# A change to a kernel

A Trainium2 kernel in raw Bass. Each change is traced through the code before it is run; then its result is given, and at the end why.

## The inputs

From the reference program:

~~~python
kernel_name = 'mk_cond_seq_d2_seqx_r4_6b415d'
~~~

The reference program's inputs, by name, type and shape:

~~~text
x: float32 [32, 64, 256]
cond_256: float32 [32, 64]
L0_cond_norm_w: float32 [256, 64]
L0_cond_up_w: float32 [2048, 256]
L0_cond_down_w: float32 [256, 1024]
L1_cond_Wd: float32 [128, 256]
L1_cond_bd: float32 [128]
L1_cond_Wu: float32 [256, 128]
L1_cond_bu: float32 [256]
L1_cond_Wdd: float32 [32768, 64]
L1_cond_bdd: float32 [32768]
L1_cond_Wdu: float32 [32768, 64]
L1_cond_bdu: float32 [32768]
~~~

## The kernel

This version passes the check below.

~~~python
import concourse.bass as bass
from concourse import mybir
from contextlib import ExitStack
def build_program(nc, x, cond, norm_w, up_w, down_w, Wd, bd, Wu, bu, Wdd, bdd, Wdu, bdu, out):
    fp32, fp32r, bf16, i32 = mybir.dt.float32, mybir.dt.float32r, mybir.dt.bfloat16, mybir.dt.int32
    ALU, ACT, AX = mybir.AluOpType, mybir.ActivationFunctionType, mybir.AxisListType
    P = 128
    B, L, D = x.shape
    H = cond.shape[1]
    F = down_w.shape[1]
    N = Wd.shape[0]
    T = B * L // P
    BT = P // L
    KD = D // P
    KF = F // P
    FC = 512
    CH = F // FC
    G = P // 32
    HH = H // 32
    ND = N // T
    NU = D // T
    EPS, DELTA_SCALE, QMAX = 1e-6, 0.1, 127.0
    ROUND = 1.5 * 2.0 ** 23
    assert (P, B, L, D, H, F, N) == (128, 32, 64, 256, 64, 1024, 128)
    x_rows = x.rearrange("(t a) l d -> (a l) t d", a=BT)
    out_rows = out.rearrange("(t a) l d -> (a l) t d", a=BT)
    wdd_v = Wdd.rearrange("(c q p r) h -> c p q (r h)", q=ND // G, p=P, r=D // 32)
    wdu_v = Wdu.rearrange("(c q p r) h -> c p q (r h)", q=NU // G, p=P, r=N // 32)
    ctx = ExitStack()
    with ctx:
        def sb(name, shape, dt=fp32):
            return ctx.enter_context(nc.sbuf_tensor(name, shape, dt))
        def pb(name, shape, dt=fp32):
            return ctx.enter_context(nc.psum_tensor(name, shape, dt))
        def sem(name):
            return ctx.enter_context(nc.semaphore(name))
        ident = sb("ident", [P, P])
        ident16 = sb("ident16", [P, P], bf16)
        ones = sb("ones", [P, P])
        x_sb = sb("x_sb", [P, T * D])
        x1b = x_sb
        x1T = sb("x1T", [P, T * KD * P])
        upT_hi = sb("upT_hi", [P, KD, 2 * F], fp32r)
        upT_lo = sb("upT_lo", [P, KD, 2 * F], fp32r)
        wqT = sb("wqT", [P, KF, D], bf16)
        WdT = sb("WdT", [P, KD, B, N])
        WuT = sb("WuT", [P, B, D])
        base_d = sb("base_d", [P, KD, N])
        base_u = sb("base_u", [P, D])
        nat_d = sb("nat_d", [P, 2, ND * D * H // P])
        nat_u = sb("nat_u", [P, 2, NU * N * H // P])
        tr_d = sb("tr_d", [P, HH, ND // G, D])
        tr_u = sb("tr_u", [P, HH, NU // G, N])
        cdiag = sb("cdiag", [P, HH, G, B])
        cond4 = sb("cond4", [P, H])
        cond4T = sb("cond4T", [P, HH, B])
        cT = sb("cT", [H, B])
        normT = sb("normT", [H, D])
        norm_sb = sb("norm_sb", [P, KD, H])
        scaleT = sb("scaleT", [P, KD, B])
        bd_sb = sb("bd_sb", [P, 1])
        bu_sb = sb("bu_sb", [P, D])
        sumsq = sb("sumsq", [P, T])
        var = sb("var", [P, T])
        nhvar = sb("nhvar", [P, T])
        rms = sb("rms", [P, T])
        newton = sb("newton", [P, T])
        first_gelu = sb("first_gelu", [P, 1])
        wabs = sb("wabs", [P, 1])
        wmean = sb("wmean", [P, 1])
        wscale = sb("wscale", [P, 1])
        xr = [sb(f"xr{u}", [P, D]) for u in range(2)]
        hT32 = sb("hT32", [P, KD, P])
        hT_hi = [sb(f"hT_hi{u}", [P, KD, P], fp32r) for u in range(2)]
        hT_lo = [sb(f"hT_lo{u}", [P, KD, P], fp32r) for u in range(2)]
        gel = sb("gel", [P, CH, FC])
        hid = sb("hid", [P, F])
        hidr = sb("hidr", [P, F])
        q16 = [sb(f"q16_{u}", [P, F], bf16) for u in range(2)]
        qT = [sb(f"qT{u}", [P, KF, P], bf16) for u in range(2)]
        amax = sb("amax", [P, 1])
        step = [sb(f"step{u}", [P, 1]) for u in range(2)]
        istep = sb("istep", [P, 1])
        ystep = [sb(f"ystep{u}", [P, 1]) for u in range(2)]
        x1 = [sb(f"x1_{u}", [P, D]) for u in range(2)]
        dnc = [sb(f"dnc{u}", [P, N]) for u in range(2)]
        dn = [sb(f"dn{u}", [P, P]) for u in range(2)]
        down_nat = sb("down_nat", [P, KD, F])
        down16 = sb("down16", [P, KD, F], bf16)
        junk = sb("junk", [P, D], bf16)
        wd_nat = hidr[:, 0:D]
        bdd_nat = hidr[:, D:2 * D]
        wu_nat = hidr[:, 2 * D:3 * D].rearrange("p (k n) -> p k n", n=N)
        bdu_nat = hidr[:, 3 * D:4 * D].rearrange("p (k n) -> p k n", n=N)
        up_nat = x1T[:, :].rearrange("p (k d) -> p k d", d=D)
        val_ps = [pb(f"val_ps{c}", [P, FC]) for c in range(CH)]
        gate_ps = [pb(f"gate_ps{c}", [P, FC]) for c in range(CH)]
        w_ps = pb("w_ps", [P, 512])
        y_ps = pb("y_ps", [P, 512])
        t_ps = pb("t_ps", [P, 512])
        gen_ps = pb("gen_ps", [P, 512])
        scale_ps = y_ps[:, 384:384 + KD * B].rearrange("p (k b) -> p k b", b=B)
        wqT_ps = [ps[:, :].bitcast(bf16).rearrange("p (k m) -> p k m", m=P) for ps in (y_ps, w_ps)]
        base_ps = y_ps
        up_T_ps = [val_ps[1], gate_ps[1], val_ps[0], gen_ps,
                   val_ps[1], gate_ps[1], w_ps, t_ps]
        dn_ps = [val_ps[0], gate_ps[0]]
        up_ps = [val_ps[1], gate_ps[1]]
        dnT_ps = gen_ps
        s_cond_in = sem("s_cond_in")
        s_norm_in = sem("s_norm_in")
        s_bias_in = sem("s_bias_in")
        s_base_in = sem("s_base_in")
        s_x_in = [sem(f"s_x_in{g}") for g in range(3)]
        s_up_in = [sem(f"s_up_in{k}") for k in range(2)]
        s_down_in = sem("s_down_in")
        s_wdd_in = [sem(f"s_wdd_in{u}") for u in range(2)]
        s_wdu_in = [sem(f"s_wdu_in{u}") for u in range(2)]
        s_ident = sem("s_ident")
        s_pool = sem("s_pool")
        s_dve = sem("s_dve")
        s_cn_T = sem("s_cn_T")
        s_cn_sb = sem("s_cn_sb")
        s_scale_ps = sem("s_scale_ps")
        s_scale = sem("s_scale")
        s_sumsq = sem("s_sumsq")
        s_var = sem("s_var")
        s_guess = sem("s_guess")
        s_newton = sem("s_newton")
        s_rms = sem("s_rms")
        s_upT_ps = sem("s_upT_ps")
        s_upT_hi = sem("s_upT_hi")
        s_upT_lo = sem("s_upT_lo")
        s_wabs = sem("s_wabs")
        s_wsum = sem("s_wsum")
        s_wscale = sem("s_wscale")
        s_wsteps = sem("s_wsteps")
        s_ternary = sem("s_ternary")
        s_down16 = sem("s_down16")
        s_wqT_ps = sem("s_wqT_ps")
        s_wqT = sem("s_wqT")
        s_base = sem("s_base")
        s_baseT_ps = sem("s_baseT_ps")
        s_baseT = sem("s_baseT")
        s_cdiag = sem("s_cdiag")
        s_xr = sem("s_xr")
        s_xT_ps = sem("s_xT_ps")
        s_hT32 = sem("s_hT32")
        s_hT_hi = sem("s_hT_hi")
        s_hT_lo = sem("s_hT_lo")
        s_u = sem("s_u")
        s_gel = sem("s_gel")
        s_hid = sem("s_hid")
        s_amax = sem("s_amax")
        s_step = sem("s_step")
        s_istep = sem("s_istep")
        s_ystep = sem("s_ystep")
        s_hidr = sem("s_hidr")
        s_q = sem("s_q")
        s_qT = [sem(f"s_qT{u}") for u in range(2)]
        s_y = sem("s_y")
        s_x1 = sem("s_x1")
        s_x1b = sem("s_x1b")
        s_x1T_ps = sem("s_x1T_ps")
        s_x1T = sem("s_x1T")
        s_tr_d = sem("s_tr_d")
        s_tr_u = sem("s_tr_u")
        s_gd_ps = sem("s_gd_ps")
        s_gu_ps = sem("s_gu_ps")
        s_gd = sem("s_gd")
        s_gu = sem("s_gu")
        s_dn_ps = sem("s_dn_ps")
        s_dnc = sem("s_dnc")
        s_dnT_ps = sem("s_dnT_ps")
        s_dn = sem("s_dn")
        s_up_ps = sem("s_up_ps")
        s_fin = sem("s_fin")
        s_out = sem("s_out")
        NEWTON = 3
        UPG = 4
        UPN = 2 * F // P * KD // UPG
        XG = [0, 2, 4, T]
        LAG = 5
        block = ctx.enter_context(nc.Block())
        def early(t, n):
            return isinstance(t, int) and t < n
        def over_tiles(engine, tile):
            for t in range(2):
                tile(t, t)
            with engine.Fori(2, T - 3, 2) as i:
                for u in range(2):
                    tile(i + u, u)
            for t in range(T - 2, T):
                tile(t, t % 2)
        def has_chunk(c):
            return not (isinstance(c, int) and c >= T)
        def has_next(t):
            return not (isinstance(t, int) and t + 1 == T)
        def up_block(k):
            return ((1 - k // 2 % 2) * 2 + k // 4) * UPG, k % KD
        @block.sync
        def _(sp):
            def load_d(c, u):
                if not early(c, 2):
                    sp.wait_ge(s_tr_d, c - 1)
                sp.dma_start(nat_d[:, u, :].rearrange("p (q m) -> p q m", q=ND // G),
                             wdd_v[c]).then_inc(s_wdd_in[u], 16)
            def load_u(c, u):
                if not early(c, 2):
                    sp.wait_ge(s_tr_u, c - 1)
                sp.dma_start(nat_u[:, u, :].rearrange("p (q m) -> p q m", q=NU // G),
                             wdu_v[c]).then_inc(s_wdu_in[u], 16)
            x_v = x_sb[:, :].rearrange("p (t d) -> p t d", d=D)
            up_v = up_w.rearrange("(g c j p) d -> c p g j d", p=P, c=CH, j=UPG)
            up_nat_v = up_nat.rearrange("p (g c j) d -> p c g j d", c=CH, j=UPG)
            def load_x(g):
                sp.dma_start(x_v[:, XG[g]:XG[g + 1], :], x_rows[:, XG[g]:XG[g + 1], :]).then_inc(s_x_in[g], 16)
            load_x(0)
            sp.dma_start(norm_sb[:, :, :], norm_w.rearrange("(k p) h -> p k h", p=P)).then_inc(s_norm_in, 16)
            for g in range(2):
                sp.dma_start(up_nat_v[:, 0, g], up_v[0][:, g]).then_inc(s_up_in[0], 16)
            load_d(0, 0)
            load_u(0, 0)
            for g in range(2):
                sp.dma_start(up_nat_v[:, 1, g], up_v[1][:, g]).then_inc(s_up_in[1], 16)
            sp.dma_start(wd_nat[:, :], Wd).then_inc(s_base_in, 16)
            sp.dma_start(bdd_nat[:, :], bdd.rearrange("(n d) -> n d", d=D)).then_inc(s_base_in, 16)
            sp.dma_start(wu_nat[:, :, :], Wu.rearrange("(k p) n -> p k n", p=P)).then_inc(s_base_in, 16)
            sp.dma_start(bdu_nat[:, :, :], bdu.rearrange("(k p n) -> p k n", p=P, n=N)).then_inc(s_base_in, 16)
            load_x(1)
            load_d(1, 1)
            sp.dma_start(down_nat[:, :, :], down_w.rearrange("(k p) f -> p k f", p=P)).then_inc(s_down_in, 16)
            load_u(1, 1)
            load_x(2)
            sp.dma_start(bd_sb[:, :], bd[:, None]).then_inc(s_bias_in, 16)
            sp.dma_start(bu_sb[:, :], bu[None, :].to_broadcast((P, D))).then_inc(s_bias_in, 16)
            def transpose_q(t, u):
                sp.wait_ge(s_down_in, 16)
                sp.wait_ge(s_q, t + 1)
                sp.dma_start_transpose(qT[u][:, :, :], q16[u][:, :]).then_inc(s_qT[u], 16)
            def tile(t, u):
                if not early(t, 1):
                    transpose_q(t - 1, 1 - u)
                if has_chunk(t + 2):
                    load_d(t + 2, u)
                    load_u(t + 2, u)
            over_tiles(sp, tile)
            transpose_q(T - 1, 1)
            for t in range(T):
                sp.wait_ge(s_fin, t + 1)
                sp.dma_start(out_rows[:, t, :], x1b[:, t * D:t * D + D]).then_inc(s_out, 16)
            sp.wait_ge(s_out, 16 * T)
        @block.gpsimd
        def _(pool):
            nc.gpsimd.memset(ones[:, :], 1.0).then_inc(s_pool, 1)
            nc.gpsimd.memset(cdiag[:, :, :, :], 0.0).then_inc(s_cdiag, 1)
            pool.wait_ge(s_pool, 1)
            nc.gpsimd.affine_select(out=ident[:, :], in_=ones[:, :], compare_op=ALU.is_equal, fill=0.0,
                                    base=0, pattern=[[-1, P]], channel_multiplier=1).then_inc(s_ident, 1)
            pool.wait_ge(s_ident, 1)
            nc.gpsimd.tensor_copy(ident16[:, :], ident[:, :]).then_inc(s_ident, 1)
            def normalise(t, u):
                pool.wait_ge(s_rms, sum(not early(t, g) for g in XG[:-1]))
                if not early(t, 2):
                    pool.wait_ge(s_xT_ps, t - 1)
                nc.gpsimd.tensor_tensor(xr[u][:, :], x_sb[:, bass.ds(t * D, D)],
                                        rms[:, bass.ds(t, 1)].to_broadcast((P, D)), ALU.mult).then_inc(s_xr, 1)
            def add_bu(t, u):
                pool.wait_ge(s_bias_in, 16 * 2)
                pool.wait_ge(s_x1, t + 1)
                nc.gpsimd.tensor_tensor(x1b[:, bass.ds(t * D, D)], x1[u][:, :], bu_sb[:, :],
                                        ALU.add).then_inc(s_x1b, 1)
            def tile(t, u):
                if not (isinstance(t, int) and t + 2 >= T):
                    normalise(t + 2, u)
                if not early(t, 2):
                    add_bu(t - 2, u)
                if early(t, 1):
                    pool.wait_ge(s_wscale, 1)
                    nc.gpsimd.tensor_scalar(down_nat[:, :, :], down_nat[:, :, :], wscale[:, :], ROUND,
                                            ALU.mult, ALU.add).then_inc(s_wsteps, 1)
                elif early(t, 2):
                    refine_rms(2)
            def refine_rms(group):
                cut = slice(XG[group], XG[group + 1])
                v, y, z = nhvar[:, cut], rms[:, cut], newton[:, cut]
                pool.wait_ge(s_guess, group + 1)
                base = (group - 1) * (4 * NEWTON - 1)
                for n in range(NEWTON):
                    nc.gpsimd.tensor_tensor(z, y, y, ALU.mult).then_inc(s_newton, 1)
                    pool.wait_ge(s_newton, base + 4 * n + 1)
                    nc.gpsimd.tensor_tensor(z, z, v, ALU.mult).then_inc(s_newton, 1)
                    pool.wait_ge(s_newton, base + 4 * n + 2)
                    nc.gpsimd.tensor_scalar(z, z, 1.5, None, ALU.add).then_inc(s_newton, 1)
                    pool.wait_ge(s_newton, base + 4 * n + 3)
                    nc.gpsimd.tensor_tensor(y, y, z, ALU.mult).then_inc(s_rms if n == NEWTON - 1 else s_newton, 1)
                    if n < NEWTON - 1:
                        pool.wait_ge(s_newton, base + 4 * n + 4)
            for t in range(2):
                normalise(t, t)
            refine_rms(1)
            over_tiles(pool, tile)
            for t in range(T - 2, T):
                add_bu(t, t % 2)
        @block.scalar
        def _(act):
            act.dma_start(cond4[:, :], cond[None, :, :].to_broadcast((G, B, H))).then_inc(s_cond_in, 16)
            act.wait_ge(s_pool, 1)
            nc.scalar.activation(first_gelu[:, :], ones[:, 0:1], ACT.Gelu)
            def square_sums(first, last):
                act.wait_ge(s_x_in[sum(first >= g for g in XG[1:])], 16)
                for t in range(first, last):
                    if t:
                        act.wait_ge(s_sumsq, t)
                    nc.scalar.activation(junk[:, :], x_sb[:, t * D:t * D + D], ACT.Square,
                                         accum_out=sumsq[:, t:t + 1]).then_inc(s_sumsq, 1)
            def variance(group):
                cut = slice(XG[group], XG[group + 1])
                act.wait_ge(s_sumsq, XG[group + 1])
                nc.scalar.activation(var[:, cut], sumsq[:, cut], ACT.Copy, scale=1.0 / D, bias=EPS)
                nc.scalar.activation(nhvar[:, cut], sumsq[:, cut], ACT.Copy, scale=-0.5 / D,
                                     bias=-0.5 * EPS).then_inc(s_var, 1)
            def hT_high(t, u):
                act.wait_ge(s_hT32, t + 1)
                if not early(t, 2):
                    act.wait_ge(s_u, CH * (t - 1))
                nc.scalar.activation(hT_hi[u][:, :, :], hT32[:, :, :], ACT.Copy).then_inc(s_hT_hi, 1)
            def gelu(t, c):
                act.wait_ge(s_u, CH * t + c + 1)
                if not early(t, 1):
                    act.wait_ge(s_hid, CH * (t - 1) + c + 1)
                nc.scalar.activation(gel[:, c, :], gate_ps[c][:, :], ACT.Gelu).then_inc(s_gel, 1)
            def copy_x1T(t):
                act.wait_ge(s_x1T_ps, t + 1)
                nc.scalar.activation(x1T[:, bass.ds(t * KD * P, KD * P)], y_ps[:, 0:KD * P],
                                     ACT.Copy).then_inc(s_x1T, 1)
            def quantise(t):
                act.wait_ge(s_istep, t + 1)
                if not early(t, 1):
                    act.wait_ge(s_q, t)
                nc.scalar.activation(hidr[:, :], hid[:, :], ACT.Copy, scale=istep[:, :],
                                     bias=ROUND).then_inc(s_hidr, 1)
            def high_part(k):
                act.wait_ge(s_upT_ps, k + 1)
                blk, kd = up_block(k)
                nc.scalar.activation(upT_hi[:, kd, blk * P:(blk + UPG) * P], up_T_ps[k][:, :],
                                     ACT.Copy).then_inc(s_upT_hi, 1)
            def tile(t, u):
                if early(t, 1):
                    for k in range(UPN // 2, UPN):
                        high_part(k)
                gelu(t, 0)
                if early(t, 2) and not early(t, 1):
                    act.wait_ge(s_ternary, 1)
                    nc.scalar.activation(down16[:, :, :], down_nat[:, :, :], ACT.Copy,
                                         bias=-ROUND).then_inc(s_down16, 1)
                if early(t, 1):
                    act.wait_ge(s_baseT_ps, 1)
                    nc.scalar.activation(base_d[:, :, :].rearrange("p k n -> p (k n)"), base_ps[:, 0:KD * N], ACT.Copy)
                    nc.scalar.activation(base_u[:, :], base_ps[:, KD * N:KD * N + D], ACT.Copy).then_inc(s_baseT, 1)
                    square_sums(XG[1], XG[2])
                    variance(1)
                if not early(t, 2):
                    copy_x1T(t - 2)
                if has_next(t):
                    hT_high(t + 1, 1 - u)
                if early(t, 1):
                    act.wait_ge(s_down_in, 16)
                    nc.scalar.activation(down16[:, :, :], down_nat[:, :, :], ACT.Abs,
                                         accum_out=wabs[:, :]).then_inc(s_wabs, 1)
                if early(t, 2) and not early(t, 1):
                    for k in range(KD):
                        act.wait_ge(s_wqT_ps, k + 1)
                        nc.scalar.activation(wqT[:, :, k * P:(k + 1) * P], wqT_ps[k],
                                             ACT.Copy).then_inc(s_wqT, 1)
                gelu(t, 1)
                if early(t, 2) and not early(t, 1):
                    square_sums(XG[2] + 4, XG[2] + 8)
                if has_next(t):
                    quantise(t)
                if early(t, 1):
                    square_sums(XG[2], XG[2] + 4)
                elif early(t, 2):
                    square_sums(XG[2] + 8, T)
                    variance(2)
            square_sums(0, XG[1])
            variance(0)
            act.wait_ge(s_scale_ps, 1)
            nc.scalar.activation(scaleT[:, :, :], scale_ps, ACT.Copy, bias=1.0).then_inc(s_scale, 1)
            for k in range(UPN // 2):
                high_part(k)
                if k == 0:
                    hT_high(0, 0)
            over_tiles(act, tile)
            def copy_dn(t, u):
                act.wait_ge(s_dn_ps, t + 1)
                if not early(t, 2):
                    act.wait_ge(s_dnT_ps, t - 1)
                nc.scalar.activation(dnc[u][:, :], dn_ps[u][:, 0:N], ACT.Copy).then_inc(s_dnc, 1)
            def relu(t, u):
                act.wait_ge(s_dnT_ps, t + 1)
                if not early(t, 2):
                    act.wait_ge(s_up_ps, t - 1)
                nc.scalar.activation(dn[u][:, :], dnT_ps[:, 0:P], ACT.Relu, bias=bd_sb[:, :]).then_inc(s_dn, 1)
            act.wait_ge(s_bias_in, 16 * 2)
            head = LAG + 3
            for t in range(head):
                copy_dn(t, t % 2)
                if t:
                    relu(t - 1, 1 - t % 2)
                if t == 1:
                    quantise(T - 1)
                if t == 2:
                    copy_x1T(T - 2)
                if t == LAG + 2:
                    copy_x1T(T - 1)
            with act.Fori(head, T - 1, 2) as i:
                for u in range(2):
                    copy_dn(i + u, u)
                    relu(i + u - 1, 1 - u)
            relu(T - 1, 1)
        @block.vector
        def _(dve):
            chain = [0]
            def link(ins):
                chain[0] += 1
                ins.then_inc(s_dve, 1)
                dve.wait_ge(s_dve, chain[0])
            def guess_rms(group):
                dve.wait_ge(s_var, group + 1)
                cut = slice(XG[group], XG[group + 1])
                nc.vector.tensor_scalar(rms[:, cut].bitcast(i32), var[:, cut].bitcast(i32), -0.5, float(0x5f3759df),
                                        ALU.mult, ALU.add).then_inc(s_guess, 1)
            def refine_rms():
                cut = slice(0, XG[1])
                v, y, z = nhvar[:, cut], rms[:, cut], newton[:, cut]
                dve.wait_ge(s_guess, 1)
                for n in range(NEWTON):
                    link(nc.vector.tensor_tensor(z, y, y, ALU.mult))
                    link(nc.vector.tensor_tensor(z, z, v, ALU.mult))
                    last_step = nc.vector.scalar_tensor_tensor(y, z, 1.5, y, ALU.add, ALU.mult)
                    if n < NEWTON - 1:
                        link(last_step)
                last_step.then_inc(s_rms, 1)
            def hT_scale(t):
                dve.wait_ge(s_xT_ps, t + 1)
                if not early(t, 1):
                    dve.wait_ge(s_hT_hi, t)
                    dve.wait_ge(s_hT_lo, t)
                nc.vector.tensor_tensor(
                    hT32[:, :, :].rearrange("p k (a l) -> p k a l", a=BT),
                    t_ps[:, 0:KD * P].rearrange("p (k a l) -> p k a l", k=KD, a=BT),
                    scaleT[:, :, bass.ds(t * BT, BT)].unsqueeze(3).to_broadcast((P, KD, BT, L)),
                    ALU.mult).then_inc(s_hT32, 1)
            def hT_low(t, u):
                dve.wait_ge(s_hT_hi, t + 1)
                if not early(t, 2):
                    dve.wait_ge(s_u, CH * (t - 1))
                nc.vector.tensor_tensor(hT_lo[u][:, :, :], hT32[:, :, :], hT_hi[u][:, :, :].bitcast(fp32),
                                        ALU.subtract).then_inc(s_hT_lo, 1)
            def transpose_d(c, u, loads):
                dve.wait_ge(s_wdd_in[u], 16 * loads)
                if not early(c, 1):
                    dve.wait_ge(s_gd_ps, c)
                for k in range(HH):
                    src = nat_d[:, u, :].rearrange("p (q r k h) -> p k q r h", k=HH, h=32, q=ND // G)
                    dst = tr_d[:, k, :, :].rearrange("p q (l r) -> p q r l", l=32)
                    last = nc.vector.transpose(dst, src[:, k])
                last.then_inc(s_tr_d, 1)
            def transpose_u(c, u, loads):
                dve.wait_ge(s_wdu_in[u], 16 * loads)
                if not early(c, 1):
                    dve.wait_ge(s_gu_ps, c)
                for k in range(HH):
                    src = nat_u[:, u, :].rearrange("p (q r k h) -> p k q r h", k=HH, h=32, q=NU // G)
                    dst = tr_u[:, k, :, :].rearrange("p q (l r) -> p q r l", l=32)
                    last = nc.vector.transpose(dst, src[:, k])
                last.then_inc(s_tr_u, 1)
            def weights_d(c):
                dve.wait_ge(s_gd_ps, c + 1)
                nc.vector.tensor_tensor(
                    WdT[:, :, :, bass.ds(c * ND, ND)].rearrange("p k b n -> p k n b"),
                    gen_ps[:, :].rearrange("p (k n b) -> p k n b", k=KD, b=B),
                    base_d[:, :, bass.ds(c * ND, ND)].unsqueeze(3).to_broadcast((P, KD, ND, B)),
                    ALU.add).then_inc(s_gd, 1)
            def weights_u(c):
                dve.wait_ge(s_gu_ps, c + 1)
                nc.vector.tensor_tensor(
                    WuT[:, :, bass.ds(c * NU, NU)].rearrange("p b d -> p d b"),
                    gen_ps[:, :].rearrange("p (d b) -> p d b", b=B),
                    base_u[:, bass.ds(c * NU, NU)].unsqueeze(2).to_broadcast((P, NU, B)),
                    ALU.add).then_inc(s_gu, 1)
            def hidden(t, c):
                dve.wait_ge(s_gel, CH * t + c + 1)
                if c == 0 and not early(t, 1):
                    dve.wait_ge(s_hidr, t)
                nc.vector.tensor_tensor(hid[:, c * FC:c * FC + FC], val_ps[c][:, :], gel[:, c, :],
                                        ALU.mult).then_inc(s_hid, 1)
            def residual(t, u):
                nc.vector.tensor_tensor(ystep[u][:, :], step[u][:, :], wmean[:, :], ALU.mult).then_inc(s_ystep, 1)
                dve.wait_ge(s_ystep, t + 1)
                dve.wait_ge(s_y, t + 1)
                if not early(t, 2):
                    dve.wait_ge(s_x1T_ps, t - 1)
                    dve.wait_ge(s_x1b, t - 1)
                nc.vector.scalar_tensor_tensor(x1[u][:, :], y_ps[:, 0:D], ystep[u][:, :],
                                               x_sb[:, bass.ds(t * D, D)], ALU.mult, ALU.add).then_inc(s_x1, 1)
            def low_part(k):
                dve.wait_ge(s_upT_hi, k + 1)
                blk, kd = up_block(k)
                nc.vector.tensor_tensor(upT_lo[:, kd, blk * P:(blk + UPG) * P], up_T_ps[k][:, :],
                                        upT_hi[:, kd, blk * P:(blk + UPG) * P].bitcast(fp32),
                                        ALU.subtract).then_inc(s_upT_lo, 1)
            dve.wait_ge(s_cond_in, 16)
            link(nc.vector.transpose(cond4T[:, :, :], cond4[:, :].rearrange("p (k h) -> p k h", h=32)))
            dve.wait_ge(s_cdiag, 1)
            for g in range(G):
                q = slice(32 * g, 32 * g + 32)
                nc.vector.tensor_scalar(cdiag[q, :, g, :], cond4T[q, :, :], DELTA_SCALE, None,
                                        ALU.mult).then_inc(s_cdiag, 1)
            dve.wait_ge(s_cn_T, 1)
            nc.vector.tensor_copy(cT[:, :], y_ps[0:H, 0:B])
            nc.vector.tensor_copy(normT[:, :], y_ps[0:H, P:P + D]).then_inc(s_cn_sb, 1)
            guess_rms(0)
            refine_rms()
            dve.wait_ge(s_scale, 1)
            hT_scale(0)
            low_part(0)
            hT_low(0, 0)
            low_part(1)
            low_part(2)
            low_part(3)
            transpose_d(0, 0, 1)
            transpose_u(0, 0, 1)
            dve.wait_ge(s_base_in, 16 * 4)
            nc.vector.scalar_tensor_tensor(wd_nat, bdd_nat, DELTA_SCALE, wd_nat, ALU.mult, ALU.add)
            nc.vector.scalar_tensor_tensor(wu_nat, bdu_nat, DELTA_SCALE, wu_nat, ALU.mult, ALU.add).then_inc(s_base, 1)
            for k in range(UPN // 2, UPN):
                low_part(k)
            def quantised(t, u):
                dve.wait_ge(s_hidr, t + 1)
                if not early(t, 2):
                    dve.wait_ge(s_qT[u], 16 * (t // 2))
                nc.vector.tensor_scalar(q16[u][:, :], hidr[:, :], -ROUND, QMAX, ALU.add,
                                        ALU.min).then_inc(s_q, 1)
            def tile(t, u):
                hidden(t, 0)
                if early(t, 1):
                    dve.wait_ge(s_baseT, 1)
                weights_d(t)
                if has_next(t):
                    hT_scale(t + 1)
                    hT_low(t + 1, 1 - u)
                    if early(t, 1):
                        guess_rms(1)
                    transpose_d(t + 1, 1 - u, (t + 1) // 2 + 1)
                hidden(t, 1)
                if early(t, 1):
                    dve.wait_ge(s_wsum, 1)
                    link(nc.vector.tensor_scalar(wmean[:, :], y_ps[:, 0:1], 1.0 / (D * F), 1e-5, ALU.mult, ALU.max))
                    nc.vector.reciprocal(wscale[:, :], wmean[:, :]).then_inc(s_wscale, 1)
                dve.wait_ge(s_hid, CH * (t + 1))
                nc.vector.tensor_reduce(amax[:, :], hid[:, :], AX.X, ALU.max,
                                        apply_absolute_value=True).then_inc(s_amax, 1)
                dve.wait_ge(s_amax, t + 1)
                nc.vector.tensor_scalar(step[u][:, :], amax[:, :], 1e-5, 1.0 / QMAX, ALU.max,
                                        ALU.mult).then_inc(s_step, 1)
                dve.wait_ge(s_step, t + 1)
                nc.vector.reciprocal(istep[:, :], step[u][:, :]).then_inc(s_istep, 1)
                weights_u(t)
                if has_next(t):
                    quantised(t, u)
                if early(t, 1):
                    dve.wait_ge(s_wsteps, 1)
                    nc.vector.tensor_scalar(down_nat[:, :, :], down_nat[:, :, :], ROUND - 1.0, ROUND + 1.0,
                                            ALU.max, ALU.min).then_inc(s_ternary, 1)
                if not early(t, 1):
                    residual(t - 1, 1 - u)
                if has_next(t):
                    transpose_u(t + 1, 1 - u, (t + 1) // 2 + 1)
                if early(t, 2) and not early(t, 1):
                    guess_rms(2)
            over_tiles(dve, tile)
            def finish(t, u):
                dve.wait_ge(s_up_ps, t + 1)
                dve.wait_ge(s_x1b, t + 1)
                nc.vector.tensor_tensor(x1b[:, bass.ds(t * D, D)], up_ps[u][:, 0:D], x1b[:, bass.ds(t * D, D)],
                                        ALU.add).then_inc(s_fin, 1)
            for t in range(LAG):
                if t == 1:
                    quantised(T - 1, 1)
                finish(t, t % 2)
            residual(T - 1, 1)
            finish(LAG, LAG % 2)
            with dve.Fori(LAG + 1, T - 1, 2) as i:
                for u in range(2):
                    finish(i + u, u)
        @block.tensor
        def _(pe):
            def warm_up(n):
                for _ in range(n):
                    nc.tensor.matmul(gate_ps[0][:, 0:P], ident16[:, :], ident16[:, :], start=True, stop=True)
            pe.wait_ge(s_ident, 2)
            warm_up(20)
            pe.wait_ge(s_cond_in, 16)
            pe.wait_ge(s_norm_in, 16)
            nc.tensor.transpose(y_ps[0:H, 0:B], cond4[0:B, :], ident[0:B, 0:B])
            for k in range(KD):
                last = nc.tensor.transpose(y_ps[0:H, P + k * P:2 * P + k * P], norm_sb[:, k, :], ident[:, :])
            last.then_inc(s_cn_T, 1)
            warm_up(8)
            pe.wait_ge(s_cn_sb, 1)
            for k in range(KD):
                last = nc.tensor.matmul(scale_ps[:, k, :], normT[:, k * P:k * P + P], cT[:, :],
                                        start=True, stop=True)
            last.then_inc(s_scale_ps, 1)
            warm_up(16)
            def transpose_up(k):
                blk, kd = up_block(k)
                pe.wait_ge(s_up_in[k // (UPN // 2)], 16 * 2)
                for j in range(UPG):
                    last = nc.tensor.transpose(up_T_ps[k][:, j * P:j * P + P],
                                               up_nat[:, blk + j, kd * P:kd * P + P], ident[:, :])
                last.then_inc(s_upT_ps, 1)
            def transpose_base():
                pe.wait_ge(s_base, 1)
                pe.wait_ge(s_scale, 1)
                for k in range(KD):
                    nc.tensor.transpose(base_ps[:, k * N:k * N + N], wd_nat[:, k * P:k * P + P], ident[:, :])
                for k in range(KD):
                    last = nc.tensor.transpose(base_ps[:, KD * N + k * P:KD * N + k * P + P], wu_nat[:, k, :],
                                               ident[:, :])
                last.then_inc(s_baseT_ps, 1)
            def transpose_x(t, u):
                pe.wait_ge(s_xr, t + 1)
                if early(t, 2):
                    if t:
                        pe.wait_ge(s_upT_lo, UPN)
                else:
                    pe.wait_ge(s_hT32, t)
                for k in range(KD):
                    last = nc.tensor.transpose(t_ps[:, k * P:k * P + P], xr[u][:, k * P:k * P + P], ident[:, :])
                last.then_inc(s_xT_ps, 1)
            def up(t, u, c):
                if not early(t, 1):
                    pe.wait_ge(s_hid, CH * (t - 1) + c + 1)
                if c == 0:
                    pe.wait_ge(s_hT_lo, t + 1)
                for n, (ps, col) in enumerate(((gate_ps[c], F + c * FC), (val_ps[c], c * FC))):
                    if early(t, 1):
                        pe.wait_ge(s_upT_lo, 2 * (2 * c + n + 1))
                    terms = [(a, w, k) for k in range(KD)
                             for a, w in ((hT_hi, upT_hi), (hT_hi, upT_lo), (hT_lo, upT_hi))]
                    for n, (a, w, k) in enumerate(terms):
                        last = nc.tensor.matmul(ps[:, :], a[u][:, k, :], w[:, k, col:col + FC],
                                                start=n == 0, stop=n == len(terms) - 1)
                last.then_inc(s_u, 1)
            def transpose_w(k):
                pe.wait_ge(s_down16, 1)
                pe.wait_ge(s_wscale, 1)
                for f in range(KF):
                    last = nc.tensor.transpose(wqT_ps[k][:, f, :], down16[:, k, f * P:f * P + P], ident16[:, :])
                last.then_inc(s_wqT_ps, 1)
            def down(t, u):
                pe.wait_ge(s_qT[u], 16 * (t // 2 + 1))
                if early(t, 1):
                    pe.wait_ge(s_wqT, KD)
                else:
                    pe.wait_ge(s_x1T, t)
                for k in range(KF):
                    last = nc.tensor.matmul(y_ps[:, 0:D], qT[u][:, k, :], wqT[:, k, :],
                                            start=k == 0, stop=k == KF - 1)
                last.then_inc(s_y, 1)
            def generate_d(c):
                pe.wait_ge(s_tr_d, c + 1)
                if not early(c, 1):
                    pe.wait_ge(s_gu, c)
                for kd in range(KD):
                    for q in range(ND // G):
                        at = (kd * (ND // G) + q) * P
                        for k in range(HH):
                            last = nc.tensor.matmul(gen_ps[:, at:at + P], tr_d[:, k, q, kd * P:kd * P + P],
                                                    cdiag[:, k, :, :].rearrange("p g b -> p (g b)"),
                                                    start=k == 0, stop=k == HH - 1)
                last.then_inc(s_gd_ps, 1)
            def generate_u(c):
                pe.wait_ge(s_tr_u, c + 1)
                pe.wait_ge(s_gd, c + 1)
                for q in range(NU // G):
                    for k in range(HH):
                        last = nc.tensor.matmul(gen_ps[:, q * P:q * P + P], tr_u[:, k, q, :],
                                                cdiag[:, k, :, :].rearrange("p g b -> p (g b)"),
                                                start=k == 0, stop=k == HH - 1)
                last.then_inc(s_gu_ps, 1)
            def transpose_x1(t, u):
                pe.wait_ge(s_x1, t + 1)
                for k in range(KD):
                    last = nc.tensor.transpose(y_ps[:, k * P:k * P + P], x1[u][:, k * P:k * P + P], ident[:, :])
                last.then_inc(s_x1T_ps, 1)
            for k in range(UPN // 2):
                transpose_up(k)
                if k == 0:
                    transpose_x(0, 0)
            warm_up(20)
            def tile(t, u):
                up(t, u, 0)
                if early(t, 1):
                    for k, (free, n) in enumerate(((s_upT_lo, 1), (s_upT_lo, 2), (None, 0), (s_hT32, 1))):
                        if free:
                            pe.wait_ge(free, n)
                        transpose_up(UPN // 2 + k)
                    transpose_base()
                    pe.wait_ge(s_cdiag, 1 + G)
                generate_d(t)
                if not early(t, 2):
                    transpose_x1(t - 2, u)
                if has_next(t):
                    transpose_x(t + 1, 1 - u)
                up(t, u, 1)
                if early(t, 1):
                    generate_u(0)
                    pe.wait_ge(s_baseT, 1)
                    pe.wait_ge(s_wabs, 1)
                    nc.tensor.matmul(y_ps[:, 0:1], ones[:, :], wabs[:, :], start=True, stop=True).then_inc(s_wsum, 1)
                elif early(t, 2):
                    for k in range(KD):
                        transpose_w(k)
                    generate_u(1)
                    down(0, 0)
                else:
                    generate_u(t)
                    down(t - 1, 1 - u)
            over_tiles(pe, tile)
            def l1_down(t):
                pe.wait_ge(s_x1T, t + 1)
                if t >= 2:
                    pe.wait_ge(s_dnc, t - 1)
                else:
                    pe.wait_ge(s_hid, CH * T - 1)
                for k in range(KD):
                    for a in range(BT):
                        at = (t * KD + k) * P + a * L
                        last = nc.tensor.matmul(dn_ps[t % 2][a * L:a * L + L, 0:N], x1T[:, at:at + L],
                                                WdT[:, k, t * BT + a, :], start=k == 0, stop=k == KD - 1)
                last.then_inc(s_dn_ps, 1)
            def l1_transpose(t):
                pe.wait_ge(s_dnc, t + 1)
                if t:
                    pe.wait_ge(s_dn, t)
                else:
                    pe.wait_ge(s_gu, T)
                nc.tensor.transpose(dnT_ps[:, 0:P], dnc[t % 2][:, :], ident[:, :]).then_inc(s_dnT_ps, 1)
            def l1_up(t):
                pe.wait_ge(s_dn, t + 1)
                if t >= 2:
                    pe.wait_ge(s_fin, t - 1)
                else:
                    pe.wait_ge(s_hid, CH * T)
                for a in range(BT):
                    last = nc.tensor.matmul(up_ps[t % 2][a * L:a * L + L, 0:D], dn[t % 2][:, a * L:a * L + L],
                                            WuT[:, t * BT + a, :], start=True, stop=True)
                last.then_inc(s_up_ps, 1)
            pe.wait_ge(s_gd, T)
            for t in range(T + 2):
                if t < T:
                    l1_down(t)
                if 1 <= t <= T:
                    l1_transpose(t - 1)
                if t >= 2:
                    l1_up(t - 2)
                if t == 2:
                    transpose_x1(T - 2, 0)
                if t == LAG + 1:
                    down(T - 1, 1)
                if t == LAG + 2:
                    transpose_x1(T - 1, 1)
_INS = ["x", "cond_256", "L0_cond_norm_w", "L0_cond_up_w", "L0_cond_down_w", "L1_cond_Wd", "L1_cond_bd",
        "L1_cond_Wu", "L1_cond_bu", "L1_cond_Wdd", "L1_cond_bdd", "L1_cond_Wdu", "L1_cond_bdu"]
def kernel(**inputs):
    import numpy as _np
    import concourse.bacc as _bacc
    from concourse import mybir as _mybir
    from concourse.bass_utils import run_bass_kernel_spmd as _run
    nc = _bacc.Bacc("TRN2", target_bir_lowering=False, num_devices=1)
    arrays, args = {}, []
    for name in _INS:
        a = _np.ascontiguousarray(inputs[name])
        arrays[f"in_{name}"] = a
        args.append(nc.dram_tensor(f"in_{name}", a.shape, _mybir.dt.from_np(a.dtype), kind="ExternalInput").ap())
    shape = inputs["x"].shape
    args.append(nc.dram_tensor("out_0", shape, _mybir.dt.float32, kind="ExternalOutput").ap())
    build_program(nc, *args)
    r = _run(nc, [arrays], core_ids=[0])
    return r.results[0]["out_0"]
~~~

## The check

Each version is built for the chip and then run in the instruction-level simulator with its race detector on. The run must end, and the outputs must be finite and agree with the reference within bounds. A version can fail by a data race, a semaphore race, a deadlock, NaN or inf, wrong values, a read of memory that it has not written, or a refusal by the build. The simulator fills memory that was never written with NaN and refuses most reads of bytes that still belong to an earlier tile.

## Change 1, to the kernel above

~~~diff
--- before.py
+++ after.py
@@ -69,7 +69,7 @@
         wabs = sb("wabs", [P, 1])
         wmean = sb("wmean", [P, 1])
         wscale = sb("wscale", [P, 1])
-        xr = [sb(f"xr{u}", [P, D]) for u in range(2)]
+        rms_t = [sb(f"rms_t{u}", [P, 1]) for u in range(2)]
         hT32 = sb("hT32", [P, KD, P])
         hT_hi = [sb(f"hT_hi{u}", [P, KD, P], fp32r) for u in range(2)]
         hT_lo = [sb(f"hT_lo{u}", [P, KD, P], fp32r) for u in range(2)]
@@ -143,7 +143,7 @@
         s_baseT_ps = sem("s_baseT_ps")
         s_baseT = sem("s_baseT")
         s_cdiag = sem("s_cdiag")
-        s_xr = sem("s_xr")
+        s_rms_t = sem("s_rms_t")
         s_xT_ps = sem("s_xT_ps")
         s_hT32 = sem("s_hT32")
         s_hT_hi = sem("s_hT_hi")
@@ -215,21 +215,21 @@
             up_nat_v = up_nat.rearrange("p (g c j) d -> p c g j d", c=CH, j=UPG)
             def load_x(g):
                 sp.dma_start(x_v[:, XG[g]:XG[g + 1], :], x_rows[:, XG[g]:XG[g + 1], :]).then_inc(s_x_in[g], 16)
-            load_x(0)
             sp.dma_start(norm_sb[:, :, :], norm_w.rearrange("(k p) h -> p k h", p=P)).then_inc(s_norm_in, 16)
             for g in range(2):
                 sp.dma_start(up_nat_v[:, 0, g], up_v[0][:, g]).then_inc(s_up_in[0], 16)
+            load_x(0)
             load_d(0, 0)
-            load_u(0, 0)
             for g in range(2):
                 sp.dma_start(up_nat_v[:, 1, g], up_v[1][:, g]).then_inc(s_up_in[1], 16)
+            load_u(0, 0)
             sp.dma_start(wd_nat[:, :], Wd).then_inc(s_base_in, 16)
             sp.dma_start(bdd_nat[:, :], bdd.rearrange("(n d) -> n d", d=D)).then_inc(s_base_in, 16)
             sp.dma_start(wu_nat[:, :, :], Wu.rearrange("(k p) n -> p k n", p=P)).then_inc(s_base_in, 16)
             sp.dma_start(bdu_nat[:, :, :], bdu.rearrange("(k p n) -> p k n", p=P, n=N)).then_inc(s_base_in, 16)
             load_x(1)
+            sp.dma_start(down_nat[:, :, :], down_w.rearrange("(k p) f -> p k f", p=P)).then_inc(s_down_in, 16)
             load_d(1, 1)
-            sp.dma_start(down_nat[:, :, :], down_w.rearrange("(k p) f -> p k f", p=P)).then_inc(s_down_in, 16)
             load_u(1, 1)
             load_x(2)
             sp.dma_start(bd_sb[:, :], bd[:, None]).then_inc(s_bias_in, 16)
@@ -259,28 +259,28 @@
                                     base=0, pattern=[[-1, P]], channel_multiplier=1).then_inc(s_ident, 1)
             pool.wait_ge(s_ident, 1)
             nc.gpsimd.tensor_copy(ident16[:, :], ident[:, :]).then_inc(s_ident, 1)
-            def normalise(t, u):
+            def take_rms(t, u):
                 pool.wait_ge(s_rms, sum(not early(t, g) for g in XG[:-1]))
                 if not early(t, 2):
-                    pool.wait_ge(s_xT_ps, t - 1)
-                nc.gpsimd.tensor_tensor(xr[u][:, :], x_sb[:, bass.ds(t * D, D)],
-                                        rms[:, bass.ds(t, 1)].to_broadcast((P, D)), ALU.mult).then_inc(s_xr, 1)
+                    pool.wait_ge(s_hid, CH * (t - 1))
+                nc.gpsimd.tensor_tensor(rms_t[u][:, :], rms[:, bass.ds(t, 1)], ones[:, 0:1],
+                                        ALU.mult).then_inc(s_rms_t, 1)
             def add_bu(t, u):
                 pool.wait_ge(s_bias_in, 16 * 2)
                 pool.wait_ge(s_x1, t + 1)
                 nc.gpsimd.tensor_tensor(x1b[:, bass.ds(t * D, D)], x1[u][:, :], bu_sb[:, :],
                                         ALU.add).then_inc(s_x1b, 1)
             def tile(t, u):
-                if not (isinstance(t, int) and t + 2 >= T):
-                    normalise(t + 2, u)
                 if not early(t, 2):
                     add_bu(t - 2, u)
+                if early(t, 3) and not early(t, 2):
+                    refine_rms(2)
+                if has_chunk(t + 2):
+                    take_rms(t + 2, u)
                 if early(t, 1):
                     pool.wait_ge(s_wscale, 1)
                     nc.gpsimd.tensor_scalar(down_nat[:, :, :], down_nat[:, :, :], wscale[:, :], ROUND,
                                             ALU.mult, ALU.add).then_inc(s_wsteps, 1)
-                elif early(t, 2):
-                    refine_rms(2)
             def refine_rms(group):
                 cut = slice(XG[group], XG[group + 1])
                 v, y, z = nhvar[:, cut], rms[:, cut], newton[:, cut]
@@ -297,7 +297,7 @@
                     if n < NEWTON - 1:
                         pool.wait_ge(s_newton, base + 4 * n + 4)
             for t in range(2):
-                normalise(t, t)
+                take_rms(t, t)
             refine_rms(1)
             over_tiles(pool, tile)
             for t in range(T - 2, T):
@@ -325,11 +325,12 @@
                 if not early(t, 2):
                     act.wait_ge(s_u, CH * (t - 1))
                 nc.scalar.activation(hT_hi[u][:, :, :], hT32[:, :, :], ACT.Copy).then_inc(s_hT_hi, 1)
-            def gelu(t, c):
+            def gelu(t, u, c):
                 act.wait_ge(s_u, CH * t + c + 1)
                 if not early(t, 1):
                     act.wait_ge(s_hid, CH * (t - 1) + c + 1)
-                nc.scalar.activation(gel[:, c, :], gate_ps[c][:, :], ACT.Gelu).then_inc(s_gel, 1)
+                act.wait_ge(s_rms_t, t + 1)
+                nc.scalar.activation(gel[:, c, :], gate_ps[c][:, :], ACT.Gelu, scale=rms_t[u][:, :]).then_inc(s_gel, 1)
             def copy_x1T(t):
                 act.wait_ge(s_x1T_ps, t + 1)
                 nc.scalar.activation(x1T[:, bass.ds(t * KD * P, KD * P)], y_ps[:, 0:KD * P],
@@ -349,7 +350,7 @@
                 if early(t, 1):
                     for k in range(UPN // 2, UPN):
                         high_part(k)
-                gelu(t, 0)
+                gelu(t, u, 0)
                 if early(t, 2) and not early(t, 1):
                     act.wait_ge(s_ternary, 1)
                     nc.scalar.activation(down16[:, :, :], down_nat[:, :, :], ACT.Copy,
@@ -373,7 +374,7 @@
                         act.wait_ge(s_wqT_ps, k + 1)
                         nc.scalar.activation(wqT[:, :, k * P:(k + 1) * P], wqT_ps[k],
                                              ACT.Copy).then_inc(s_wqT, 1)
-                gelu(t, 1)
+                gelu(t, u, 1)
                 if early(t, 2) and not early(t, 1):
                     square_sums(XG[2] + 4, XG[2] + 8)
                 if has_next(t):
@@ -490,12 +491,12 @@
                     gen_ps[:, :].rearrange("p (d b) -> p d b", b=B),
                     base_u[:, bass.ds(c * NU, NU)].unsqueeze(2).to_broadcast((P, NU, B)),
                     ALU.add).then_inc(s_gu, 1)
-            def hidden(t, c):
+            def hidden(t, u, c):
                 dve.wait_ge(s_gel, CH * t + c + 1)
                 if c == 0 and not early(t, 1):
                     dve.wait_ge(s_hidr, t)
-                nc.vector.tensor_tensor(hid[:, c * FC:c * FC + FC], val_ps[c][:, :], gel[:, c, :],
-                                        ALU.mult).then_inc(s_hid, 1)
+                nc.vector.scalar_tensor_tensor(hid[:, c * FC:c * FC + FC], val_ps[c][:, :], rms_t[u][:, :],
+                                               gel[:, c, :], ALU.mult, ALU.mult).then_inc(s_hid, 1)
             def residual(t, u):
                 nc.vector.tensor_tensor(ystep[u][:, :], step[u][:, :], wmean[:, :], ALU.mult).then_inc(s_ystep, 1)
                 dve.wait_ge(s_ystep, t + 1)
@@ -521,8 +522,6 @@
             dve.wait_ge(s_cn_T, 1)
             nc.vector.tensor_copy(cT[:, :], y_ps[0:H, 0:B])
             nc.vector.tensor_copy(normT[:, :], y_ps[0:H, P:P + D]).then_inc(s_cn_sb, 1)
-            guess_rms(0)
-            refine_rms()
             dve.wait_ge(s_scale, 1)
             hT_scale(0)
             low_part(0)
@@ -530,6 +529,8 @@
             low_part(1)
             low_part(2)
             low_part(3)
+            guess_rms(0)
+            refine_rms()
             transpose_d(0, 0, 1)
             transpose_u(0, 0, 1)
             dve.wait_ge(s_base_in, 16 * 4)
@@ -544,7 +545,7 @@
                 nc.vector.tensor_scalar(q16[u][:, :], hidr[:, :], -ROUND, QMAX, ALU.add,
                                         ALU.min).then_inc(s_q, 1)
             def tile(t, u):
-                hidden(t, 0)
+                hidden(t, u, 0)
                 if early(t, 1):
                     dve.wait_ge(s_baseT, 1)
                 weights_d(t)
@@ -554,7 +555,7 @@
                     if early(t, 1):
                         guess_rms(1)
                     transpose_d(t + 1, 1 - u, (t + 1) // 2 + 1)
-                hidden(t, 1)
+                hidden(t, u, 1)
                 if early(t, 1):
                     dve.wait_ge(s_wsum, 1)
                     link(nc.vector.tensor_scalar(wmean[:, :], y_ps[:, 0:1], 1.0 / (D * F), 1e-5, ALU.mult, ALU.max))
@@ -614,7 +615,7 @@
                 last = nc.tensor.matmul(scale_ps[:, k, :], normT[:, k * P:k * P + P], cT[:, :],
                                         start=True, stop=True)
             last.then_inc(s_scale_ps, 1)
-            warm_up(16)
+            warm_up(6)
             def transpose_up(k):
                 blk, kd = up_block(k)
                 pe.wait_ge(s_up_in[k // (UPN // 2)], 16 * 2)
@@ -631,15 +632,16 @@
                     last = nc.tensor.transpose(base_ps[:, KD * N + k * P:KD * N + k * P + P], wu_nat[:, k, :],
                                                ident[:, :])
                 last.then_inc(s_baseT_ps, 1)
-            def transpose_x(t, u):
-                pe.wait_ge(s_xr, t + 1)
+            def transpose_x(t):
+                for g in (0,) if early(t, XG[1]) else (1,) if early(t, 3) else (1, 2):
+                    pe.wait_ge(s_x_in[g], 16)
                 if early(t, 2):
                     if t:
                         pe.wait_ge(s_upT_lo, UPN)
                 else:
                     pe.wait_ge(s_hT32, t)
                 for k in range(KD):
-                    last = nc.tensor.transpose(t_ps[:, k * P:k * P + P], xr[u][:, k * P:k * P + P], ident[:, :])
+                    last = nc.tensor.transpose(t_ps[:, k * P:k * P + P], x_sb[:, bass.ds(t * D + k * P, P)], ident[:, :])
                 last.then_inc(s_xT_ps, 1)
             def up(t, u, c):
                 if not early(t, 1):
@@ -700,8 +702,8 @@
             for k in range(UPN // 2):
                 transpose_up(k)
                 if k == 0:
-                    transpose_x(0, 0)
-            warm_up(20)
+                    transpose_x(0)
+            warm_up(16)
             def tile(t, u):
                 up(t, u, 0)
                 if early(t, 1):
@@ -715,7 +717,7 @@
                 if not early(t, 2):
                     transpose_x1(t - 2, u)
                 if has_next(t):
-                    transpose_x(t + 1, 1 - u)
+                    transpose_x(t + 1)
                 up(t, u, 1)
                 if early(t, 1):
                     generate_u(0)
~~~

### Trace

**1. Hunks in order.**
- Buffers `xr[2]` [P,D] go, and `rms_t[2]` [P,1] come in.
- Semaphore `s_xr` becomes `s_rms_t`.
- Sync queue: `load_x(0)`, `load_u(0, 0)` and the `down_nat` load change places.
- Pool: `normalise` becomes `take_rms`, with a wait on `s_hid`. In `tile` the order becomes `add_bu`, `refine_rms(2)` under a new condition, then `take_rms(t + 2, u)`. The preamble calls `take_rms`.
- Scalar: `gelu(t, u, c)` waits on `s_rms_t` and scales by `rms_t[u]`.
- Vector: `hidden(t, u, c)` becomes `scalar_tensor_tensor` with `rms_t[u]`. `guess_rms(0)`/`refine_rms()` move behind `low_part(3)`.
- Tensor: warm-ups go 16→6 and 20→16. `transpose_x(t)` reads `x_sb` and waits on `s_x_in`.

**2. Constants.** T = 32·64/128 = 16, CH = 2, KD = 2, UPN = 8, XG = [0, 2, 4, 16]. `over_tiles` runs t = 0, 1 as Python ints, then `engine.Fori(2, T - 3, 2)` with i = 2, 4, ..., 12 and t = i + u as a loop value, then 14 and 15 as ints. `early(t, n)` is `isinstance(t, int) and t < n`, so it is False for every loop value.

**3. Arithmetic.** Is moving the rms factor legal? The up projection is linear, and each row of `gate_ps` and `val_ps` belongs to one token on one partition. `x_sb` row p and `rms[p, t]` belong to the same token. Gelu takes `scale * in`, so it gets rms·gate, and `hidden` forms (val·rms)·gel. The algebra holds.

**4. Operands.** `hidden` has one PSUM tensor input (`val_ps`), one SBUF tensor (`gel`) and a [P,1] SBUF pointer scalar. The Trainium skill's PSUM page limits Vector to one PSUM tensor input, which is kept. All start at partition 0. A Scalar activation may take its scale as a per-partition pointer. The Pool multiply reads only SBUF: `rms` and `ones[:, 0:1]`, the latter written before `pool.wait_ge(s_pool, 1)`. Transposes read fp32 `x_sb` with an fp32 identity into `t_ps`. These forms are acceptable.

**5. Sync reordering.** Does a moved load share a counter with another transfer? `s_x_in[g]`, `s_wdd_in[u]`, `s_wdu_in[u]` and `s_down_in` each have the same increments as before. The two loads of `s_up_in[k]` are awaited at 32, their full sum. The moved initial loads contain no wait on compute, since `load_d/load_u` with c < 2 skip theirs.

**6. `rms_t` handoff.** Who writes before `gelu(t, u, c)` reads? `act.wait_ge(s_rms_t, t + 1)` covers it. `hidden` has no such wait, but `dve.wait_ge(s_gel, CH * t + c + 1)` follows a gelu that itself waited. For reuse, `take_rms(t + 2, u)` waits `s_hid >= 2(t + 1)`, which covers both halves of `hidden(t)`, and each hidden follows its gelu. For t = 2 the value is 2; for t = 4 it is 6. Both reads of the old slot are closed.

**7. Start-up ordering.** Vector runs `hT_scale(0)`, `low_part(0)`, `hT_low(0, 0)`, `low_part(1..3)`, then the rms chain. Does Scalar need `s_rms_t` before it supplies these? No: `variance(0)`, `scaleT`, `high_part(0..3)` and `hT_high(0, 0)` all precede its first gelu. `guess_rms(0)` needs `s_var >= 1`, already supplied. `refine_rms()` raises `s_rms` to 1. Pool then runs `take_rms(0)` and `take_rms(1)`, both waiting for 1, since the sum for t = 0 or 1 counts only XG entry 0.

**8. `transpose_x` waits.** t = 0, 1 wait on group 0, and t = 2 waits on group 1. The call for t = 2 comes from integer tile 1, so `early(t, 3)` is true there. t = 3 is first a loop value and waits on groups 1 and 2, which cover it. `t_ps` reuse still waits on `s_upT_lo` at 8 or `s_hT32` at t. `add_bu(t)` overwrites the x columns only after `s_x1 >= t + 1`, itself behind `down(t)`, long after Tensor's in-order `transpose_x(t)`. No overlap is found.

**9. Group 1 of rms.** Pool's preamble runs `refine_rms(1)`, which waits `s_guess >= 2`. Vector supplies that in tile 0 after `hT_low(1, 1)`, which depends on no later Pool work. Its last step raises `s_rms` to 2. Pool tile 0 then runs `take_rms(2, 0)` with `s_rms >= 2` and `s_hid >= 2`, and Vector provides both halves of hidden(0) before it waits on `s_wsteps`. Pool next waits on `s_wscale`, which Vector also sends before that wait. Tile 0 completes.

**10. Group 2 of rms.** On which trip is `refine_rms(2)` now issued? The old call sat in `elif early(t, 2):`, reached by integer t = 1. The new guard is `if early(t, 3) and not early(t, 2):`, true only for an integer t equal to 2. Walking the Pool's trips: t = 0 gives `not early(0, 2)` False; t = 1 likewise False; t = 2..13 are loop values, so `early(t, 3)` is False; t = 14 and 15 are ints but not below 3. The call is never emitted.

**11. Does something else supply the third increment of `s_rms`?** Its increments are Vector's `last_step.then_inc(s_rms, 1)`, once, and Pool's last Newton step inside `refine_rms(group)`, called now only for group 1. The total is 2 for the whole kernel.

**12. First wait that needs 3.** Pool tile 1 runs `take_rms(3, 1)`: `early(3, 4)` is true, so the sum is 2 and it passes once `s_hid >= 4`. Entering the loop with i = 2, u = 0, Pool runs `add_bu(0, 0)`, then `take_rms(4, 0)`. There t + 2 is a loop value, so every `not early` is True, the sum is 3, and `pool.wait_ge(s_rms, 3)` can never be met. Pool stops with `s_rms_t` at 4.

**13. Spread.** Scalar's gelu for t = 4 waits `s_rms_t >= 5` and stops. Vector stops on `s_gel >= 9`, Tensor at `up(5, ...)` or earlier on `s_hid`. Sync cannot reach `s_out` at 256. Unrefined `rms` columns for group 2 are never consumed, so wrong values do not come first.

**14. Weighing.** The slot reuse, direct x reads and operand forms close on the printed waits. The missing `refine_rms(2)` leaves a wait without its increment on every schedule. The forecast is a hang at the Pool's first loop trip, with no data race seen ahead of it.

Verdict before the run: it deadlocks (chance of passing: 2 in 100).

### Result

The version was refused by the build.

~~~text
AssertionError: a register-held lhsT / LDWEIGHTS address is not supported with float32 operands
  line 735, in _: over_tiles(pe, tile)
  line 192, in over_tiles: tile(i + u, u)
  line 720, in tile: transpose_x(t + 1)
  line 644, in transpose_x: last = nc.tensor.transpose(t_ps[:, k * P:k * P + P], x_sb[:, bass.ds(t * D + k * P, P)], ident[:, :])
~~~

## Trying a fix

The message refuses a float32 lhsT whose address is held in a register. Line 644 is the transpose in `transpose_x`, reached from line 720. The change made its stationary operand `x_sb[:, bass.ds(t * D + k * P, P)]`; inside `over_tiles`, `t` is the loop value of `engine.Fori`. Before, it was `xr[u]`, picked by the Python int `u`, so its address was fixed. A repair can give Tensor constant columns of `x_sb`. Copying x to a buffer again would restore the removed Pool stage, so Tensor's tile sequence is unrolled instead. Its other float32 stationary operands in `tile` already have fixed addresses. Separately, steps 10 to 12 hold: `refine_rms(2)` is never emitted, so `s_rms` stops at 2. It belongs in integer trip 1, before `take_rms(4, 0)`.

~~~diff
--- before.py
+++ after.py
@@ -274,6 +274,4 @@
                 if not early(t, 2):
                     add_bu(t - 2, u)
-                if early(t, 3) and not early(t, 2):
-                    refine_rms(2)
                 if has_chunk(t + 2):
                     take_rms(t + 2, u)
@@ -282,4 +280,6 @@
                     nc.gpsimd.tensor_scalar(down_nat[:, :, :], down_nat[:, :, :], wscale[:, :], ROUND,
                                             ALU.mult, ALU.add).then_inc(s_wsteps, 1)
+                elif early(t, 2):
+                    refine_rms(2)
             def refine_rms(group):
                 cut = slice(XG[group], XG[group + 1])
@@ -733,5 +733,6 @@
                     generate_u(t)
                     down(t - 1, 1 - u)
-            over_tiles(pe, tile)
+            for t in range(T):
+                tile(t, t % 2)
             def l1_down(t):
                 pe.wait_ge(s_x1T, t + 1)
~~~

With integers 0 to 15, every `x_sb` transpose address is constant, while parity, waits and accumulation order stay as in the loop. Pool trip 1 waits for `s_guess` at 3; Vector supplies it at the end of its tile 1 without needing later Pool work, and `s_rms` then reaches 3 before `take_rms(4, 0)`. The remaining risks are the longer Tensor program, another operand restriction behind this refusal, and an unseen race. None is apparent in the printed waits. Chance of passing: 86 in 100.

The patched version passed the check.

The pass confirms the two mends together; neither was tested alone, and the patched version was not run on a chip. The patch cures the refusal: every Tensor transpose address is now constant. It keeps the direct x reads and the late rms factor, adds no wait for the transposes, and gives up only Tensor's `Fori`, for a longer program. A plain Pool copy of x into alternating buffers was another place to mend.

## Why change 1 failed

The deciding rule comes from the build's message and concerns how the stationary operand is addressed, not its values or its order. `x_sb` is float32 by the default of `sb`. What protected these lines before was the staging buffer: the Python integer u picked it, and the only register offset on that path was in Pool's multiply that filled it.

The second fault has its own rule: `early` is true only for a Python integer, so a call that needs `early(t, 3)` to be true in trip 2 of `over_tiles` is never issued. It has to stand in an integer trip that comes before the first wait on its result.

On a chip. The build refuses this version, so no program exists and nothing reaches a chip.

The trace in hindsight. Step 4 went wrong. It says "Transposes read fp32 `x_sb` with an fp32 identity into `t_ps`. These forms are acceptable", which judged dtype and memory but not the address. Step 8 then recorded that t = 3 is "first a loop value" and used that only for waits.

The printed code showed the novelty: `bass.ds` with a loop value now reached a float32 `nc.tensor.transpose` input. The x1T and WdT offsets on the Tensor queue come from the unrolled `for t in range(T + 2)`.

Steps 10 to 12 hold by the code. That hang was never run, because the build stops earlier, and the patched version mends it along with the refusal. Step 13 names the wrong stop for Tensor: with Vector held in `hidden(4, u, 0)`, `weights_d(4)` never runs, so Tensor would stop in `generate_u(4)` on `pe.wait_ge(s_gd, c + 1)`, before `up(5, ...)` and not on `s_hid`. Step 14 ranked the hang first, although a build refusal precedes any run, and it repeated step 4's error when it counted the operand forms as closed by the printed waits: no wait bears on how an operand is addressed.

To carry over. When a change makes a TensorE transpose or matmul read its source directly instead of through a staging buffer, check whether the stationary operand's offset now depends on a `Fori` value, and with which dtype: this build refuses a register-held address there with float32. Check that before following semaphores.
